# A change to a kernel

A Trainium2 kernel in Tile for eight cores. Each change is traced through the code before it is run; then its result is given, and at the end why.

## The inputs

From the reference program:

~~~python
kernel_name = 'mk_xattn_ffn_d1_seqx_r4_fa5268'
~~~

The reference program's inputs, by name, type and shape, before any split over the cores:

~~~text
x: bfloat16 [16, 512, 256]
ctx_768: bfloat16 [16, 1601, 192]
L0_xattn_Wq: bfloat16 [256, 256]
L0_xattn_Wk: bfloat16 [192, 256]
L0_xattn_Wv: bfloat16 [192, 256]
L0_xattn_Wo: bfloat16 [256, 256]
L0_xattn_bo: bfloat16 [256]
L0_ffn_w_gate: bfloat16 [704, 256]
L0_ffn_w_up: bfloat16 [704, 256]
L0_ffn_w_down: bfloat16 [256, 704]
~~~

## The kernel

This version passes the check below.

~~~python
from concourse import mybir
import concourse.bass as bass
from concourse.masks import make_identity
A = mybir.AluOpType
AF = mybir.ActivationFunctionType
AX = mybir.AxisListType
F32 = mybir.dt.float32
BF = mybir.dt.bfloat16
I32 = mybir.dt.int32
PSUM = bass.MemoryType.PSUM
B = 2
N = 512
M = 1601
NCH = 13
MT = 65
D = 256
C = 192
FF = 704
def input_shard_spec():
    core = ("core_a", "core_b", "hbm")
    return {"x": (core, None, None), "ctx_768": (core, None, None)}
def elems(ap):
    n = 1
    for s in ap.shape[1:]:
        n *= s
    return n
class Meter:
    def __init__(self, eng, cost, key, rate):
        self.eng, self.cost, self.key, self.rate = eng, cost, key, rate
    def __getattr__(self, name):
        fn = getattr(self.eng, name)
        def call(*args, **kw):
            out = kw.get("out", args[0] if args else None)
            aps = [a for a in (out, kw.get("in_"), kw.get("in0"), kw.get("in1")) if hasattr(a, "shape")]
            self.cost[self.key] += self.rate(name, out, aps)
            return fn(*args, **kw)
        return call
def dve_rate(name, out, aps):
    n = max(elems(a) for a in aps)
    bf = all(a.dtype == BF for a in aps)
    if name == "reciprocal":
        r = 8.3
    elif name in ("tensor_copy", "tensor_scalar", "memset"):
        r = 0.3 if bf else 0.6
    elif name == "tensor_tensor":
        r = 0.55 if bf else 1.04
    else:
        r = 1.04
    return 0.09 + n * r * 1e-3
def pool_rate(name, out, aps):
    return 0.1 + max(elems(a) for a in aps) * 2.1e-3
def pe_rate(name, out, aps):
    return elems(out)
class Kern:
    def __init__(self, tc, ins, outs):
        self.tc, self.nc, self.ins, self.out = tc, tc.nc, ins, outs[0]
        self.cost = dict(dve=0.0, pool=0.0, pe=0, m=0)
        self.V = Meter(tc.nc.vector, self.cost, "dve", dve_rate)
        self.G = Meter(tc.nc.gpsimd, self.cost, "pool", pool_rate)
        self.T = Meter(tc.nc.tensor, self.cost, "pe", pe_rate)
    def quant(self, src, P, F, dst, pre, pool, sfx=""):
        w, V, G = self.work, self.V, self.G
        nb = F // 16
        blk = lambda ap: ap.rearrange("p (b k) -> p b k", k=16)
        bc = lambda ap: ap.unsqueeze(2).to_broadcast([P, nb, 16])
        am = w.tile([P, nb], F32, name="q_am", tag="q_am" + sfx, bufs=1 if sfx else 2)
        sc = w.tile([P, nb], F32, name="q_sc", tag="q_sc" + sfx, bufs=1 if sfx else 2)
        r = w.tile([P, nb], F32, name="q_r", tag="q_r" + sfx, bufs=1 if sfx else 2)
        v = w.tile([P, F], F32, name="q_v", tag="q_v" + sfx, bufs=1 if sfx else 2)
        e = w.tile([P, F], I32, name="q_e", tag="q_e" + sfx, bufs=1)
        m = w.tile([P, F], BF, name="q_m", tag="q_m" + sfx, bufs=1 if sfx else 2)
        t = w.tile([P, F], BF, name="q_t", tag="q_t" + sfx, bufs=1 if sfx else 2)
        q = w.tile([P, F], BF, name="q_q", tag="q_q" + sfx, bufs=1 if sfx else 2)
        V.tensor_reduce(out=am[:], in_=blk(src), axis=AX.X, op=A.max, apply_absolute_value=True)
        V.tensor_scalar(out=sc[:], in0=am[:], scalar1=pre / 6.0, scalar2=1e-12, op0=A.mult, op1=A.max)
        V.reciprocal(out=r[:], in_=sc[:])
        V.tensor_scalar(out=r[:], in0=r[:], scalar1=pre * (1.0 - 2.0 ** -20), scalar2=None, op0=A.mult)
        (G if pool > 0 else V).tensor_tensor(out=blk(v[:]), in0=blk(src), in1=bc(r[:]), op=A.mult)
        yield "np"
        V.tensor_scalar(out=e[:], in0=v[:].bitcast(I32), scalar1=0x7F800000, scalar2=None, op0=A.bitwise_and)
        V.tensor_scalar(out=m[:], in0=e[:].bitcast(F32), scalar1=1.0, scalar2=96.0, op0=A.max, op1=A.mult)
        (G if pool > 1 or pool < 0 else V).tensor_tensor(out=t[:], in0=v[:], in1=m[:], op=A.add)
        yield "np"
        V.tensor_tensor(out=q[:], in0=t[:], in1=m[:], op=A.subtract)
        (G if pool > 2 else V).tensor_tensor(out=blk(dst), in0=blk(q[:]), in1=bc(sc[:]), op=A.mult)
    def consts(self):
        nc, k = self.nc, self.keep
        self.ident_b = k.tile([128, 128], BF, name="ident_b")
        self.ident_f = k.tile([128, 128], F32, name="ident_f")
        self.mhalf = k.tile([128, 4], F32, name="mhalf")
        self.wz = k.tile([128, 512], BF, name="wz")
        nc.vector.memset(self.wz[:], 0.0)
        make_identity(nc, self.ident_b[:])
        nc.gpsimd.memset(self.mhalf[:], -0.5)
    def load(self):
        nc, k, ins = self.nc, self.keep, self.ins
        self.xs, self.cs = [], []
        for b in range(B):
            self.xs.append(k.tile([128, 4, D], BF, name=f"xs{b}"))
            self.cs.append(k.tile([128, NCH, C], BF, name=f"cs{b}"))
        self.wq_r = k.tile([128, 2, D], BF, name="wq_r")
        self.wk_r = k.tile([128, 2, D], BF, name="wk_r")
        self.wv = k.tile([128, 2, D], BF, name="wv")
        self.wo = k.tile([128, 2, D], BF, name="wo")
        self.bo = k.tile([128, D], BF, name="bo")
        def ld_x(b, eng):
            eng.dma_start(out=self.xs[b][:], in_=ins["x"][b].rearrange("(t p) d -> p t d", p=128))
        def ld_c(b, eng, eng2):
            src = ins["ctx_768"][b][0:1536].rearrange("(p c) k -> p c k", c=12)
            for i, e in ((0, eng), (1, eng2)):
                e.dma_start(out=self.cs[b][:, 6 * i:6 * i + 6, :], in_=src[:, 6 * i:6 * i + 6, :])
            eng2.dma_start(out=self.cs[b][0:MT, 12, :], in_=ins["ctx_768"][b][1536:M])
        ld_x(0, nc.sync)
        ld_c(0, nc.scalar, nc.sync)
        nc.scalar.dma_start(out=self.wk_r[:, 0, :], in_=ins["L0_xattn_Wk"][0:128])
        nc.scalar.dma_start(out=self.wk_r[64:128, 1, :], in_=ins["L0_xattn_Wk"][128:C])
        nc.sync.dma_start(out=self.wq_r[:], in_=ins["L0_xattn_Wq"][:, :].rearrange("(k p) e -> p k e", p=128))
        nc.scalar.dma_start(out=self.wv[:, 0, :], in_=ins["L0_xattn_Wv"][0:128])
        nc.scalar.dma_start(out=self.wv[64:128, 1, :], in_=ins["L0_xattn_Wv"][128:C])
        ld_x(1, nc.sync)
        ld_c(1, nc.sync, nc.sync)
        nc.sync.dma_start(out=self.wo[:], in_=ins["L0_xattn_Wo"][:, :].rearrange("(k p) e -> p k e", p=128))
        nc.sync.dma_start(out=self.bo[:], in_=ins["L0_xattn_bo"][:].unsqueeze(0).to_broadcast([128, D]))
        self.wg_r = k.tile([128, 6, D], BF, name="wg_r")
        self.wu_r = k.tile([128, 6, D], BF, name="wu_r")
        self.wd_r = k.tile([128, 2, FF], BF, name="wd_r")
        for t, nm in ((self.wg_r, "L0_ffn_w_gate"), (self.wu_r, "L0_ffn_w_up")):
            nc.sync.dma_start(out=t[:, 0:5, :], in_=ins[nm][0:640].rearrange("(i p) k -> p i k", p=128))
            nc.sync.dma_start(out=t[0:64, 5, :], in_=ins[nm][640:FF])
        nc.sync.dma_start(out=self.wd_r[:], in_=ins["L0_ffn_w_down"][:, :].rearrange("(i p) k -> p i k", p=128))
    def pads(self):
        nc, k = self.nc, self.keep
        self.wq = k.tile([128, 2, 8, 32], BF, name="wq")
        self.wk = k.tile([128, 2, 8, 32], BF, name="wk")
        self.va = [k.tile([128, NCH, 16, 17], BF, name=f"va{b}") for b in range(B)]
        nc.vector.memset(self.wk[:], 0.0)
        nc.vector.memset(self.wq[:], 0.0)
        nc.vector.memset(self.wk_r[0:64, 1, :], 0.0)
        nc.vector.memset(self.wv[0:64, 1, :], 0.0)
        nc.vector.memset(self.kT[0][:, 0:2, 1600:NCH * 128], 0.0)
        nc.gpsimd.memset(self.va[0][:, :, :, 16:17], 1.0)
        nc.gpsimd.tensor_copy(out=self.wk[:, 0, :, 0:16], in_=self.wk_r[:, 0, 0:128].rearrange("p (h d) -> p h d", d=16))
        nc.gpsimd.tensor_copy(out=self.wk[64:128, 1, :, 0:16], in_=self.wk_r[64:128, 1, 0:128].rearrange("p (h d) -> p h d", d=16))
    def late_pads(self):
        nc = self.nc
        for i in range(2):
            nc.vector.tensor_scalar(out=self.wq[:, i, :, 0:16], in0=self.wq_r[:, i, 0:128].rearrange("p (h d) -> p h d", d=16),
                                    scalar1=0.25, scalar2=None, op0=A.mult)
    def ln(self, src, P, T, dst, tag):
        nc, w = self.nc, self.work
        st = w.tile([128, 4, 6], F32, name="ln_st" + tag, tag="ln_st" + tag)
        mv = w.tile([128, 4, 2], F32, name="ln_mv" + tag, tag="ln_mv" + tag)[:, 0:T]
        rs = w.tile([128, 4], F32, name="ln_rs" + tag, tag="ln_rs" + tag)[:, 0:T]
        for t in range(T):
            self.V.bn_stats(out=st[:, t, :], in_=src(t))
        for t in range(T):
            self.V.bn_aggr(out=mv[:, t, :], in_=st[:, t, :])
        self.V.tensor_scalar(out=rs, in0=mv[:, :, 1], scalar1=1e-5, scalar2=None, op0=A.add)
        self.G.tensor_tensor(out=rs, in0=rs, in1=self.mhalf[:, 0:T], op=A.pow)
        yield "np"
        for t in range(T):
            self.V.tensor_scalar(out=dst(t), in0=src(t), scalar1=mv[:, t, 0:1], scalar2=rs[:, t:t + 1],
                                    op0=A.subtract, op1=A.mult)
    def evict(self, out, in_):
        self.ev += 1
        if self.ev % 2 and self.startup:
            self.nc.scalar.copy(out=out, in_=in_)
        else:
            self.V.tensor_copy(out=out, in_=in_)
    def ps_m(self, shape, dt):
        self.cost["m"] += 1
        return self.psm_cur.tile(shape, dt, name="pm", tag="m")
    def ctx_T(self, b):
        nc, k = self.nc, self.keep
        cT0, cT1 = self.cT[b] = (self.work.tile([128, M], BF, name="cT0", tag="cT0", bufs=1),
                                 self.work.tile([128, M], BF, name="cT1", tag="cT1", bufs=1))
        for part, (dst, w0, pw) in enumerate(((cT0, 0, 128), (cT1, 64, 128))):
            for c0 in range(0, NCH, 8):
                ps = self.ps_m([128, 1024], BF)
                tot = 0
                for c in range(c0, min(NCH, c0 + 8)):
                    mm = 128 if c < 12 else MT
                    self.T.transpose(ps[0:pw, (c - c0) * 128:(c - c0) * 128 + mm], self.cs[b][0:mm, c, w0:w0 + pw],
                                        self.ident_b[0:mm, 0:mm])
                    tot += mm
                self.evict(dst[0:pw, c0 * 128:c0 * 128 + tot], ps[0:pw, 0:tot])
                yield "go"
        yield
    def x_T(self, b, t0, nt):
        w = self.work
        xn = w.tile([128, 4, D], BF, name="xn", tag="xn", bufs=1)[:, 0:nt, :]
        if b not in self.xT:
            self.xT[b] = w.tile([128, 2, N], BF, name="xT", tag="xT", bufs=1)
        yield from self.ln(lambda t: self.xs[b][:, t0 + t, :], 128, nt, lambda t: xn[:, t, :], "1")
        yield
        ps = self.ps_m([128, 1024], BF)
        for kk in range(2):
            for t in range(nt):
                self.T.transpose(ps[:, (kk * nt + t) * 128:(kk * nt + t + 1) * 128], xn[:, t, kk * 128:(kk + 1) * 128], self.ident_b[:])
        self.evict(self.xT[b][:, :, t0 * 128:(t0 + nt) * 128], ps[:, 0:256 * nt].rearrange("p (k n) -> p k n", k=2))
        yield
    def k01(self, m0):
        mw = min(512, M - m0)
        for g in range(2):
            ps = self.ps_m([128, 512], F32)
            for i in range(2):
                self.T.matmul(ps[:, 0:mw], lhsT=self.wk[:, i, 4 * g:4 * g + 4, :], rhs=self.cT[0][i][:, m0:m0 + mw], start=i == 0, stop=i == 1)
            self.evict(self.kT[0][:, g, m0:m0 + mw], ps[:, 0:mw])
            self.ready.add(("k", 0, g, m0 // 512))
            yield "go"
    def q01(self, n0):
        ps = self.ps_m([128, 512], F32)
        for g in range(2):
            for kk in range(2):
                self.T.matmul(ps[:, g * 256:(g + 1) * 256], lhsT=self.wq[:, kk, 4 * g:4 * g + 4, :], rhs=self.xT[0][:, kk, n0:n0 + 256],
                              start=kk == 0, stop=kk == 1)
        for g in range(2):
            if n0 == 0:
                self.qT[0][g] = self.keep.tile([128, N], BF, name=f"qT0{g}")
            self.evict(self.qT[0][g][:, n0:n0 + 256], ps[:, g * 256:(g + 1) * 256])
            self.ready.add(("q", 0, g, n0 // 256))
        yield "go"
    def qk2(self, b, hf):
        nc, k, w = self.nc, self.keep, self.work
        cT, xT = self.cT[b], self.xT[b]
        kst = w.tile([128, M], BF, name="kst", tag="kst", bufs=1)
        qst = w.tile([128, N], BF, name="qst", tag="qst", bufs=1)
        for g in (2 * hf, 2 * hf + 1):
            self.G.memset(self.kT[b][:, g, :], 0.0)
            qt = self.qT[b][g] = k.tile([128, N], BF, name=f"qT{b}{g}")
            self.G.memset(qt[:], 0.0)
        ps = self.ps_m([128, N], F32)
        for kk in range(2):
            self.T.matmul(ps[:], lhsT=self.wq_r[:, kk, 128 * hf:128 * hf + 128], rhs=xT[:, kk, :], start=kk == 0, stop=kk == 1)
        self.V.tensor_scalar(out=qst[:], in0=ps[:], scalar1=0.25, scalar2=None, op0=A.mult)
        for g in (2 * hf, 2 * hf + 1):
            qt = self.qT[b][g]
            for j in range(4):
                r = 64 * (g % 2) + 16 * j
                nc.sync.dma_start(out=qt[32 * j:32 * j + 16, :], in_=qst[r:r + 16, :])
        yield "go"
        for m0, mw in ((0, 512), (512, 512), (1024, 512), (1536, MT)):
            ps = self.ps_m([128, 512], F32)
            for i in range(2):
                self.T.matmul(ps[:, 0:mw], lhsT=self.wk_r[:, i, 128 * hf:128 * hf + 128], rhs=cT[i][:, m0:m0 + mw], start=i == 0, stop=i == 1)
            self.evict(kst[:, m0:m0 + mw], ps[:, 0:mw])
            if m0 < 1536:
                yield "go"
        for g in (2 * hf, 2 * hf + 1):
            for j in range(4):
                r = 64 * (g % 2) + 16 * j
                nc.sync.dma_start(out=self.kT[b][32 * j:32 * j + 16, g, 0:M], in_=kst[r:r + 16, :])
            self.ready.update([("q", b, g, 0), ("q", b, g, 1)] + [("k", b, g, i) for i in range(4)])
        yield "go"
    def vproj(self, b, c1=0):
        nc = self.nc
        cT0, cT1 = self.cT[b]
        for c0 in range(c1, NCH, 2):
            nc2 = min(2, NCH - c0)
            ps = self.ps_m([128, 512], F32)
            for c in range(c0, c0 + nc2):
                mm = 128 if c < 12 else MT
                o = (c - c0) * D
                self.T.matmul(ps[0:mm, o:o + D], lhsT=cT0[:, c * 128:c * 128 + mm], rhs=self.wv[:, 0, :], start=True, stop=False)
                self.T.matmul(ps[0:mm, o:o + D], lhsT=cT1[:, c * 128:c * 128 + mm], rhs=self.wv[:, 1, :], start=False, stop=True)
            mm = 128 if c0 < 12 else MT
            self.evict(self.va[b][0:mm, c0:c0 + nc2, :, 0:16].rearrange("p c h d -> p (c h) d"),
                       ps[0:mm, 0:D * nc2].rearrange("p (h d) -> p h d", d=16))
            self.ready.update(("v", b, c) for c in range(c0, c0 + nc2))
            yield "go"
    def phase(self, b, n0, W):
        per = 512 // W
        for sg in range(4 // per):
            pairs = [(sg * per + gl, c) for c in range(NCH) for gl in range(per)]
            for i in range(NCH):
                for j in range(4):
                    yield dict(b=b, n0=n0, W=W, j=j, pairs=pairs[i * per:(i + 1) * per], first=i == 0, last=i == NCH - 1, sg=sg)
    def scores(self, un, u, warm=0):
        nc = self.nc
        nb = 3 - u % 2
        s = self.pss.tile([128, 512 * nb], F32, name=f"s{nb}", tag=f"s{nb}")
        W = un[0]["W"]
        for _ in range(warm):
            nc.tensor.matmul(s[:, 0:512], lhsT=self.wz[:, 0:128], rhs=self.wz[:], start=True, stop=True)
        for q in range(512 // W):
            for i, bk in enumerate(un):
                r = slice(32 * bk["j"], 32 * bk["j"] + 32)
                g, c = bk["pairs"][q]
                nc.tensor.matmul(s[:, i * 512 + q * W:i * 512 + (q + 1) * W], lhsT=self.kT[bk["b"]][r, g, c * 128:c * 128 + 128],
                                 rhs=self.qT[bk["b"]][g][r, bk["n0"]:bk["n0"] + W], start=True, stop=True)
        return s
    def exp(self, un, s):
        p = self.pp.tile([128, 1536], BF, name="p", tag="p")
        self.nc.scalar.activation(out=p[:, 0:512 * len(un)], in_=s[:, 0:512 * len(un)], func=AF.Exp)
        return p
    def av4(self, grp):
        nc = self.nc
        W = grp[0][0]["W"]
        per = 512 // W
        for q in range(per):
            for bk, p, i in grp:
                j, b = bk["j"], bk["b"]
                g, c = bk["pairs"][q]
                mm = 128 if c < 12 else MT
                gl = g % per
                nc.tensor.matmul(self.o[32 * j:32 * j + 17, gl * W:(gl + 1) * W], lhsT=self.va[b][0:mm, c, 4 * g + j, :],
                                 rhs=p[0:mm, i * 512 + q * W:i * 512 + (q + 1) * W], start=bk["first"] and q == 0, stop=c == NCH - 1,
                                 skip_group_check=True)
        bk = grp[-1][0]
        if bk["last"]:
            self.norm_a(bk)
            return bk
    def norm_a(self, bk):
        bk["os"] = os = self.work.tile([128, 512], F32, name="os", tag="os", bufs=1)
        self.nc.vector.tensor_copy(out=os[:], in_=self.o[:])
    def norm_b(self, bk):
        nc, w, os = self.nc, self.work, bk["os"]
        b, W, sg = bk["b"], bk["W"], bk["sg"]
        ps = self.ps_m([128, 512], F32)
        for t in range(4):
            nc.tensor.transpose(ps[:, t * 128:(t + 1) * 128], os[:, t * 128:(t + 1) * 128], self.ident_f[:])
        v = ps[:].rearrange("p (t h e) -> p t h e", t=4, h=4)
        rc = w.tile([128, 4, 4], F32, name="rc", tag="rc")
        nc.vector.reciprocal(out=rc[:], in_=v[:, :, :, 16])
        nt = W // 128
        per = 512 // W
        for gl in range(per):
            g = sg * per + gl
            t0 = bk["n0"] // 128
            for tl in range(nt):
                i = gl * nt + tl
                nc.vector.tensor_tensor(out=self.on[b][:, t0 + tl, 64 * g:64 * g + 64].rearrange("p (h d) -> p h d", d=16),
                                        in0=v[:, i, :, 0:16], in1=rc[:, i, :].unsqueeze(2).to_broadcast([128, 4, 16]), op=A.mult)
        yield
    def w_quant(self, k):
        src = (self.wg_r, self.wu_r)[k]
        for i0, ni, P in ((0, 2, 128), (2, 2, 128), (4, 1, 128), (5, 1, 64)):
            ap = src[0:P, i0:i0 + ni, :].rearrange("p i k -> p (i k)")
            yield from self.quant(ap, P, ni * D, ap, 1.0, 3)
            yield "np"
        ap = self.wd_r[:, k, :]
        yield from self.quant(ap, 128, FF, ap, 1.0, 3)
        yield "np"
        self.wq_left -= 1
    def w_T(self):
        nc, k = self.nc, self.keep
        self.wgT = k.tile([128, 2, FF], BF, name="wgT")
        self.wuT = k.tile([128, 2, FF], BF, name="wuT")
        self.wdT = k.tile([128, 6, D], BF, name="wdT")
        self.G.memset(self.wdT[64:128, 5, :], 0.0)
        while self.wq_left:
            yield "wait"
        for src, dst in ((self.wg_r, self.wgT), (self.wu_r, self.wuT)):
            for kk in range(2):
                ps = self.ps_m([128, 1024], BF)
                for i in range(6):
                    P = 128 if i < 5 else 64
                    self.T.transpose(ps[:, i * 128:i * 128 + P], src[0:P, i, kk * 128:(kk + 1) * 128], self.ident_b[0:P, 0:P])
                self.V.tensor_copy(out=dst[:, kk, :], in_=ps[:, 0:FF])
                yield "go"
        for c0, nch in ((0, 4), (4, 2)):
            ps = self.ps_m([128, 1024], BF)
            for c in range(c0, c0 + nch):
                P = 128 if c < 5 else 64
                for i in range(2):
                    self.T.transpose(ps[0:P, (c - c0) * 256 + i * 128:(c - c0) * 256 + i * 128 + 128],
                                        self.wd_r[:, i, c * 128:c * 128 + P], self.ident_b[:])
            nf = 4 if c0 == 0 else 1
            self.V.tensor_copy(out=self.wdT[:, c0:c0 + nf, :].rearrange("p c d -> p (c d)"), in_=ps[:, 0:256 * nf])
            if c0:
                self.V.tensor_copy(out=self.wdT[0:64, 5, :], in_=ps[0:64, 256:512])
            yield "go"
        yield
        self.wt_done = True
    def ffn(self, b, t0, nt):
        w, V, G, T = self.work, self.V, self.G, self.T
        flat = lambda ap: ap.rearrange("p t d -> p (t d)")
        psb = self.ps_m([128, 1024], BF)
        for i in range(nt):
            for kk in range(2):
                T.transpose(psb[:, i * 256 + kk * 128:i * 256 + (kk + 1) * 128], self.on[b][:, t0 + i, kk * 128:(kk + 1) * 128], self.ident_b[:])
        oT = w.tile([128, 4, 128], BF, name="oT", tag="oT")[:, 0:2 * nt, :]
        V.tensor_copy(out=flat(oT), in_=psb[:, 0:256 * nt])
        xb = w.tile([128, 2, D], F32, name="xb", tag="xb")[:, 0:nt, :]
        G.tensor_tensor(out=xb, in0=self.xs[b][:, t0:t0 + nt, :], in1=self.bo[:].unsqueeze(1).to_broadcast([128, nt, D]), op=A.add)
        yield
        ps = self.ps_m([128, 512], F32)
        for i in range(nt):
            for kk in range(2):
                T.matmul(ps[:, i * D:(i + 1) * D], lhsT=oT[:, 2 * i + kk, :], rhs=self.wo[:, kk, :], start=kk == 0, stop=kk == 1)
        x1 = w.tile([128, 2, D], F32, name="x1", tag="x1")[:, 0:nt, :]
        V.tensor_tensor(out=flat(x1), in0=ps[:, 0:D * nt], in1=flat(xb), op=A.add)
        h0 = w.tile([128, 2, D], F32, name="h0", tag="h0")[:, 0:nt, :]
        yield from self.ln(lambda i: x1[:, i, :], 128, nt, lambda i: h0[:, i, :], "2")
        hq = w.tile([128, 2, D], BF, name="hq", tag="hq")[:, 0:nt, :]
        yield from self.quant(flat(h0), 128, nt * D, flat(hq), 1.0, 0, "f")
        yield
        psb = self.ps_m([128, 1024], BF)
        for i in range(nt):
            for kk in range(2):
                T.transpose(psb[:, i * 256 + kk * 128:i * 256 + (kk + 1) * 128], hq[:, i, kk * 128:(kk + 1) * 128], self.ident_b[:])
        hT = w.tile([128, 4, 128], BF, name="hT", tag="hT")[:, 0:2 * nt, :]
        V.tensor_copy(out=flat(hT), in_=psb[:, 0:256 * nt])
        yield
        gT = w.tile([128, 2, 6, 128], BF, name="gT", tag="gT")[:, 0:nt]
        left = [nt]
        self.put(*[self.glu(b, t0, nt, i, hT, gT, x1, left) for i in range(nt)])
    def glu(self, b, t0, nt, i, hT, gT, x1, left):
        w, V, G, T = self.work, self.V, self.G, self.T
        flat = lambda ap: ap.rearrange("p t d -> p (t d)")
        while not self.wt_done:
            yield "wait"
        h2 = w.tile([128, FF], F32, name="h2", tag="h2")
        for f0 in range(0, FF, 256):
            fw = min(256, FF - f0)
            ps = self.ps_m([128, 512], F32)
            for o0, wT in ((0, self.wgT), (256, self.wuT)):
                for kk in range(2):
                    T.matmul(ps[:, o0:o0 + fw], lhsT=hT[:, 2 * i + kk, :], rhs=wT[:, kk, f0:f0 + fw], start=kk == 0, stop=kk == 1)
            yield "hold"
            th = w.tile([128, 256], F32, name="th", tag="th")
            self.nc.scalar.activation(out=th[:, 0:fw], in_=ps[:, 0:fw], func=AF.Tanh, scale=0.5)
            w1 = w.tile([128, 256], F32, name="w1", tag="w1")
            V.scalar_tensor_tensor(out=w1[:, 0:fw], in0=th[:, 0:fw], scalar=1.0, in1=ps[:, 0:fw], op0=A.add, op1=A.mult)
            V.tensor_tensor(out=h2[:, f0:f0 + fw], in0=w1[:, 0:fw], in1=ps[:, 256:256 + fw], op=A.mult)
            yield "go" if f0 + 256 < FF else "np"
        gq = w.tile([128, 768], BF, name="gq", tag="gq")
        G.memset(gq[:, FF:768], 0.0)
        yield from self.quant(h2[:], 128, FF, gq[:, 0:FF], 0.5, 0 if self.tail else 2)
        yield
        psb = self.ps_m([128, 1024], BF)
        for c in range(6):
            T.transpose(psb[:, c * 128:(c + 1) * 128], gq[:, c * 128:(c + 1) * 128], self.ident_b[:])
        V.tensor_copy(out=gT[:, i].rearrange("p i n -> p (i n)"), in_=psb[:, 0:768])
        left[0] -= 1
        if left[0]:
            return
        yield
        ps = self.ps_m([128, 512], F32)
        for i in range(nt):
            for c in range(6):
                T.matmul(ps[:, i * D:(i + 1) * D], lhsT=gT[:, i, c, :], rhs=self.wdT[:, c, :], start=c == 0, stop=c == 5)
        V.tensor_tensor(out=flat(self.mine[b][:, t0:t0 + nt, :]), in0=ps[:, 0:D * nt], in1=flat(x1), op=A.add)
        self.ready.update((b, t) for t in range(t0, t0 + nt))
        yield
    def gather(self, b, t0, nt):
        nc, tc = self.nc, self.tc
        mine, every = self.mine[b][:, t0:t0 + nt, :], self.every.tile([128, 8, nt * D], BF, name="every", tag="every")
        with tc.collective(replica_groups=[list(range(8))], shared_outs=[every[:]], sems=1) as cc:
            (recv,) = cc.sems
            cc.remote_dma_broadcast_einops(every[:], mine.rearrange("p t d -> p (t d)"), remote_sem=recv, repeat="R p f -> S p R f")
            cc.wait_inc(recv, 16, acquire=[every[:]])
        ov = self.out[:, :, :].rearrange("(r b) (t p) d -> b p r t d", b=B, p=128)[b]
        ev = every[:].rearrange("p r (t d) -> p r t d", t=nt)
        for r in range(8):
            nc.sync.dma_start(out=ov[:, r, t0:t0 + nt], in_=ev[:, r])
    def drain(self, gen):
        for _ in gen:
            pass
    def main(self):
        nc = self.nc
        stream = []
        for b, n0, W in ((0, 0, 256), (0, 256, 256), (1, 0, 256), (1, 256, 128), (1, 384, 128)):
            stream += list(self.phase(b, n0, W))
        units = []
        while stream:
            nb = 2 if len(units) % 2 else 3
            while any(a["W"] != stream[0]["W"] for a in stream[:nb]):
                nb -= 1
            units.append(stream[:nb])
            stream = stream[nb:]
        class Job:
            def __init__(self, gen):
                self.gen, self.ready, self.name = gen, 0.0, gen.__name__
                self.np = gen.__name__ == "w_quant"
        def chain(*gens):
            for g in gens:
                yield from g
        queue, active, held = [], [], []
        clk = dict(now=0.0, dve=0.0, pool=0.0, mi=0, cols=0)
        mfree = [0.0, 0.0]
        cost = self.cost
        def put(*gens):
            queue.extend(Job(g) for g in gens)
        self.put = put
        def advance(job):
            cost.update(dve=0.0, pool=0.0, pe=0, m=0)
            try:
                r = next(job.gen)
            except StopIteration:
                r = "end"
            t = clk["now"]
            if cost["dve"]:
                t = clk["dve"] = max(t, clk["dve"]) + cost["dve"]
            if cost["pool"]:
                t = clk["pool"] = max(t, clk["pool"]) + cost["pool"]
            job.np = r == "np"
            job.ready = t + (0.6 if cost["dve"] or cost["pool"] else 0.0) - (0.8 if job.np else 0.0)
            for _ in range(cost["m"]):
                mfree[clk["mi"] % len(mfree)] = job.ready
                clk["mi"] += 1
            clk["cols"] += cost["pe"]
            return r
        def step(limit, only_np=False):
            for job in list(queue):
                n = sum(j.name == job.name for j in active)
                if job.name == "ffn" and (n or self.wq_left) or job.name == "glu" and n > 1:
                    continue
                queue.remove(job)
                active.append(job)
            for job in list(active):
                if job in held or job.ready > clk["now"]:
                    continue
                if not job.np and (only_np or mfree[clk["mi"] % len(mfree)] > clk["now"]):
                    continue
                if clk["dve"] > clk["now"] + limit:
                    return False
                active.remove(job)
                r = advance(job)
                if r == "hold":
                    held.append(job)
                    job.mi = (clk["mi"] - 1) % len(mfree)
                    mfree[job.mi] = 1e9
                if r == "go":
                    job.ready = 0.0
                if r != "end":
                    active.append(job)
                if r != "wait":
                    return True
            return False
        def post():
            for job in list(held):
                held.remove(job)
                advance(job)
                clk["now"] += 0.27
                mfree[job.mi] = job.ready
        def need(un, av):
            for bk in un:
                for g, c in bk["pairs"]:
                    keys = [("v", bk["b"], c)] if av else [("q", bk["b"], g, bk["n0"] // 256), ("k", bk["b"], g, c // 4)]
                    while any(k not in self.ready for k in keys):
                        late.append(clk["now"])
                        advance(first)
        def scores(u, warm=0):
            need(units[u], False)
            return self.scores(units[u], u, warm)
        late = []
        def ones():
            self.G.memset(self.va[1][:, :, :, 16:17], 1.0)
            self.G.tensor_copy(out=self.ident_f[:], in_=self.ident_b[:])
            yield "go"
        put(chain(self.k01(512), self.v0, self.k01(1024), self.k01(1536), ones(), self.x_T(0, 2, 2), self.qk2(0, 1), self.q01(256),
                  self.x_T(1, 0, 4), self.ctx_T(1), self.qk2(1, 0), self.qk2(1, 1), self.vproj(1)))
        first = queue[0]
        put(self.w_quant(0), self.w_quant(1), self.w_T())
        nu = len(units)
        ss = {0: scores(0), 1: scores(1)}
        ps = {}
        norms = []
        pend = []
        def av():
            while len(pend) >= 4:
                grp = pend[:4]
                del pend[:4]
                need([x[0] for x in grp], True)
                done = self.av4(grp)
                if done is not None:
                    clk["dve"] = max(clk["dve"], clk["now"]) + 0.6
                    norms.append(done)
                    return
        def norm(end=False):
            if not norms or not end and norms[0]["n0"] + norms[0]["W"] == N and norms[0]["b"] == 1:
                return False
            done = norms.pop()
            self.drain(self.norm_b(done))
            clk["dve"] = max(clk["dve"], clk["now"]) + 1.5
            mfree[clk["mi"] % len(mfree)] = clk["dve"]
            clk["mi"] += 1
            clk["cols"] += 512
            t0, nt = done["n0"] // 128, done["W"] // 128
            if done["sg"] == nt - 1:
                put(self.ffn(done["b"], t0, nt))
                if nt == 2 or end:
                    put(self.gath_gen(done["b"], 0 if t0 == 0 else 2, 2))
            return True
        def exp(u):
            clk["now"] += 0.1 + 0.45 * len(units[u])
            p = self.exp(units[u], ss.pop(u))
            pend.extend((bk, p, i) for i, bk in enumerate(units[u]))
        for u in range(0, nu, 2):
            exp(u)
            if u + 2 < nu:
                ss[u + 2] = scores(u + 2)
            av()
            post()
            near = any(bk["last"] for x in units[u + 1:u + 4] for bk in x)
            if u % 10 == 0: print("S", u, {k: round(v, 1) for k, v in clk.items()}, [round(x, 1) for x in mfree], [(j.gen.__name__, round(j.ready, 1)) for j in active], len(held), len(queue))
            if first in active and not near:
                step(1.2)
            while step(0.0 if near else 1.2, True):
                pass
            if u + 1 < nu:
                exp(u + 1)
            if u + 3 < nu:
                ss[u + 3] = scores(u + 3, warm=min(2, max(0, -(-(1350 - clk["cols"]) // 512))))
            clk["cols"] = 0
            norm()
            while clk["cols"] < 1300 and step(0.0 if near else 1.2):
                pass
            while step(0.0 if near else 1.2, True):
                pass
        while pend:
            norm()
            av()
        def finish():
            self.tail = True
            mfree[:] = [clk["now"]] * 5
            clk["mi"] = 0
            norm(True)
            while active or queue:
                clk["now"] += 0.2
                post()
                while step(1.0):
                    pass
            print('late', len(late), late[:5], late[-5:], 'now', clk['now'])
        return finish
    def gath_gen(self, b, t0, nt):
        while any((b, t) not in self.ready for t in range(t0, t0 + nt)):
            yield "wait"
        self.gather(b, t0, nt)
        yield
    def run(self):
        tc = self.tc
        with (
            tc.tile_pool(name="keep", bufs=1) as self.keep,
            tc.tile_pool(name="work", bufs=2) as self.work,
            tc.tile_pool(name="pp", bufs=5) as self.pp,
            tc.tile_pool(name="every", bufs=2) as self.every,
            tc.tile_pool(name="pso", bufs=1, space=PSUM) as self.pso,
            tc.tile_pool(name="psm", bufs=2, space=PSUM) as self.psm,
        ):
            k = self.keep
            self.ev = 0
            self.ready = set()
            self.wt_done = False
            self.wq_left = 2
            self.qT, self.cT, self.xT = [{}, {}], {}, {}
            self.kT = [k.tile([128, 4, NCH * 128], BF, name=f"kT{b}") for b in range(B)]
            self.mine = [k.tile([128, 4, D], BF, name=f"mine{b}") for b in range(B)]
            self.on = [k.tile([128, 4, D], BF, name=f"on{b}") for b in range(B)]
            self.o = self.pso.tile([128, 512], F32, name="o")
            self.startup = True
            self.tail = False
            E = mybir.EngineType
            with tc.manual_schedule(engines={E.PE, E.Activation, E.DVE, E.Pool}):
                self.load()
                self.consts()
                with tc.tile_pool(name="pst", bufs=5, space=PSUM) as self.psm_cur:
                    for _ in range(13):
                        ps = self.ps_m([128, 512], F32)
                        self.nc.tensor.matmul(ps[:], lhsT=self.wz[:, 0:128], rhs=self.wz[:], start=True, stop=True)
                    self.pads()
                    self.nc.vector.memset(self.o[:], 0.0)
                    xt = self.x_T(0, 0, 2)
                    next(xt)
                    self.late_pads()
                    ct = self.ctx_T(0)
                    for _ in range(4):
                        next(ct)
                    next(xt)
                    self.drain(ct)
                    self.drain(self.k01(0))
                    self.drain(xt)
                    self.drain(self.q01(0))
                    self.v0 = self.vproj(0)
                    next(self.v0)
                self.startup = False
                self.psm_cur = self.psm
                with tc.tile_pool(name="pss", bufs=1, space=PSUM, reuse_waits="tile") as self.pss:
                    finish = self.main()
                with tc.tile_pool(name="pst2", bufs=5, space=PSUM, reuse_waits="tile") as self.psm_cur:
                    finish()
def kernel(tc, ins, outs):
    Kern(tc, ins, outs).run()
~~~

## The check

Each version is built for the chip and then run in the instruction-level simulator with its race detector on. The run must end, and the outputs must be finite and agree with the reference within bounds. A version can fail by a data race, a semaphore race, a deadlock, NaN or inf, wrong values, a read of memory that it has not written, or a refusal by the build. The simulator fills memory that was never written with NaN and refuses most reads of bytes that still belong to an earlier tile. Tile gives a tile its slot at its first write; tiles of one tag take their slots in the order in which the code first writes them, while other ready work may be reordered; a deadlock over slots is found when the kernel is built. The race detector takes semaphore waits and drains, with what follows from them, as order. Queue order serves between TensorE's matmuls and transposes, except in the row-tile case below; on another engine it does not order a compute instruction's write after an earlier compute instruction's read, whatever the distance. It also counts as data races, when nothing orders them, two engines on one PSUM bank and 32-partition quadrant, reads included; two matmuls from different row tiles of one tiling mode into one bank and quadrant; and two Pool instructions in which different Q7 cores both read or both write the same 16 partitions, the cores being counted from each operand's start partition. A wait on an engine's compute instruction covers its earlier compute instructions. Most reads of SBUF or PSUM bytes last written under another tensor's name are refused, padding included.

## Change 1, to the kernel above

~~~diff
--- before.py
+++ after.py
@@ -226,6 +226,8 @@
         kst = w.tile([128, M], BF, name="kst", tag="kst", bufs=1)
         qst = w.tile([128, N], BF, name="qst", tag="qst", bufs=1)
         for g in (2 * hf, 2 * hf + 1):
+            if g in self.qT[b]:
+                continue
             self.G.memset(self.kT[b][:, g, :], 0.0)
             qt = self.qT[b][g] = k.tile([128, N], BF, name=f"qT{b}{g}")
             self.G.memset(qt[:], 0.0)
@@ -504,6 +506,8 @@
         def step(limit, only_np=False):
             for job in list(queue):
                 n = sum(j.name == job.name for j in active)
+                if job.name == "w_quant" and clk["now"] < 20:
+                    continue
                 if job.name == "ffn" and (n or self.wq_left) or job.name == "glu" and n > 1:
                     continue
                 queue.remove(job)
@@ -513,8 +517,8 @@
                     continue
                 if not job.np and (only_np or mfree[clk["mi"] % len(mfree)] > clk["now"]):
                     continue
-                if clk["dve"] > clk["now"] + limit:
-                    return False
+                if clk["dve"] > clk["now"] + (limit if job is first or first not in active else limit - 0.6):
+                    continue
                 active.remove(job)
                 r = advance(job)
                 if r == "hold":
@@ -524,7 +528,7 @@
                 if r == "go":
                     job.ready = 0.0
                 if r != "end":
-                    active.append(job)
+                    active.insert(0 if job is first else len(active), job)
                 if r != "wait":
                     return True
             return False
@@ -549,7 +553,19 @@
             self.G.memset(self.va[1][:, :, :, 16:17], 1.0)
             self.G.tensor_copy(out=self.ident_f[:], in_=self.ident_b[:])
             yield "go"
-        put(chain(self.k01(512), self.v0, self.k01(1024), self.k01(1536), ones(), self.x_T(0, 2, 2), self.qk2(0, 1), self.q01(256),
+        def vs(n):
+            for _ in range(n):
+                next(self.v0)
+                yield "go"
+        def setup():
+            for g in (2, 3):
+                self.G.memset(self.kT[0][:, g, :], 0.0)
+                self.qT[0][g] = self.keep.tile([128, N], BF, name=f"qT0{g}")
+                self.G.memset(self.qT[0][g][:], 0.0)
+            self.G.memset(self.va[1][:, :, :, 16:17], 1.0)
+            self.G.tensor_copy(out=self.ident_f[:], in_=self.ident_b[:])
+        setup()
+        put(chain(self.k01(512), vs(2), self.k01(1024), self.x_T(0, 2, 2), vs(1), self.qk2(0, 1), vs(1), self.k01(1536), self.v0, self.q01(256),
                   self.x_T(1, 0, 4), self.ctx_T(1), self.qk2(1, 0), self.qk2(1, 1), self.vproj(1)))
         first = queue[0]
         put(self.w_quant(0), self.w_quant(1), self.w_T())
~~~

### Trace

1. The diff, hunk by hunk.
 - `qk2`: skips the zeroing and allocation of `qT[b][g]` and the zeroing of `kT[b][:, g, :]` when `g in self.qT[b]`.
 - `step`, queue loop: holds back `w_quant` while `clk["now"] < 20`.
 - `step`, DVE test: `return False` becomes `continue`. The limit shrinks by 0.6 for other jobs while `first` is active.
 - `active.insert`: `first` goes to index 0, others to the end.
 - Chain: `vs`, `setup` and `setup()` are added and `ones()` is dropped from the chain. The order changes to k01(512), vs(2), k01(1024), x_T(0,2,2), vs(1), qk2(0,1), vs(1), k01(1536), v0, q01(256), then the batch 1 work. Buffers written by `setup` are `kT[0]`, `qT0{2,3}`, `va[1]` and `ident_f`; the reordered chain also takes PSUM tag `m`.

2. Is each skipped write replaced? For batch 0, `setup` runs for g = 2, 3: `memset(self.kT[0][:, g, :], 0.0)`, a tile `qT0{g}`, and its memset. `qk2(0,1)` has hf = 1, so its groups are 2 and 3, both present, and it skips. It then runs `qt = self.qT[b][g]` before the DMA, so no stale `qt` is used. For batch 1, `self.qT[1]` is `{}`: hf = 0 creates 0, 1 and hf = 1 creates 2, 3. Groups 0 and 1 of batch 0 come from `q01(0)`, which ran before `main`. Names and shapes match the old ones, and the keep pool gets one tile of each name, so no bytes are added.

3. Does zeroing kT[0] in `setup` destroy projected keys? `k01(0)` wrote g = 0, 1, columns 0:512. `setup` touches only g = 2, 3 across all 1664 columns. The scatter DMA `kT[b][32*j:32*j+16, g, 0:M]` is traced later and overlaps the memset, so Tile orders it behind. Rows 16:32 of each strip and columns 1601:1664 stay zero. For g = 0, 1 the pad memset `1600:NCH*128` is traced in `pads`, before `k01(1536)` writes 1536:1601. Column 1600 is overwritten by the later write, as intended.

4. `va[1]` ones and `ident_f`: `setup` writes both, and its body matches `ones()`. `ident_b` was built in `consts`. The first reader of `ident_f` is `norm_b`, far later. `vproj(1)` fills columns 0:16 of each head. For c = 12 only rows 0:65 are filled and `av4` reads `0:mm` with mm = 65. Closed.

5. `vs` and `v0` trips. `vproj(0)` has c0 = 0, 2, ..., 12, seven yields. Startup takes c0 = 0. `vs(2)` takes 2 and 4, `vs(1)` takes 6, the second `vs(1)` takes 8, and `self.v0` takes 10 and 12. No `next` inside `vs` meets exhaustion, which would raise RuntimeError. All thirteen `("v",0,c)` keys are set.

6. Do the rotating inputs survive the new order? `cT0`, `cT1`, `xT`, `xn`, `kst`, `qst` have bufs=1.
 - `cT[0]` is read by k01(512), k01(1024), qk2(0,1), k01(1536) and v0, all before `ctx_T(1)` allocates.
 - `xT[0]` needs all 512 columns in `qk2(0,1)`. Startup gives 0:256, and `x_T(0,2,2)` precedes qk2.
 - `q01(256)` reads `xT[0]` before `x_T(1,0,4)` reallocates.
 - `xn` from x_T(0,2,2) is released before x_T(1) writes it.
 No reader is left behind a new owner.

7. Is a key missing when scores run? `need` loops `advance(first)` until the keys are there. Unit 0 needs ("q",0,0..1,0) and ("k",0,0..1,0), both from startup. In phase (0,0,256), sg = 0 reaches c = 12 after 48 blocks (about 24 in model time), needing `k01(1536)`. In sg = 1 the ("q",0,2..3,0) keys come from qk2(0,1). Phase n0 = 256 needs ("q",0,g,1), from `q01(256)` and qk2. Every key has a producer in the chain, so the loop ends.

8. Can `need` bypass `mfree` while a glu is held? That would be serious. With two `m` slots, an eviction placed on DVE ahead of the held glu's `w1`/`h2` could wait on a slot that those operations release. Holds require `wt_done`, which follows both w_quants. Those start at 20 or later and carry roughly 15 of Pool work each, and the first ffn is put at about 51. The chain has about 46 steps in all and `qk2(1,0)` ends at step 34. Its deadline is the first batch 1 score, near model time 102, about 40 loop trips away. Each trip not marked near calls `step(1.2)` at least once, then `step` again until 1300 columns, and `first` now stands at index 0. The change makes the chain earlier, so `need` should not fire in that window. The estimate is by model, not an exact replay, so some risk stays.

9. Can `norm()` meet two held slots? Between `post()` and `norm()` only one full `step` runs. The others are `only_np`, while a glu reaches `"hold"` from non-np states. One held slot A leaves `mi` pointing at B, which `norm_b` takes. Later `step`s see `mfree` = 1e9 on A. `post()` comes after the next exp, and that exp's scores were issued earlier on PE, so `tanh` is not stuck behind blocked work.

10. Does the reordering of jobs starve a slot? `w_quant` pairs share `q_v`, `q_m`, `q_t`, `q_q` with bufs 2. `q_e` has one buffer but is written and read inside one advance. Non-first jobs still append to the end, so they alternate as before; the DVE test is equal among them, so `continue` does not prefer one. `"glu" and n > 1` caps glus at two, and they begin after the weight work is over. ffn waits on `wq_left`; delay until 20 leaves the weights ready around 55 to 65. Later ffns arrive about 50 apart for the first three, so `x1` and `hT` (two buffers) are not over-claimed by this shift.

11. Does the 20 gate deadlock the loop? `w_T` returns `"wait"` until `wq_left` is 0. `clk["now"]` rises with every exp, passing 20 early. `while step(...)` ends since `"wait"` does not return True.

12. Pool legality and neighbours: the memsets and the copy in `setup` touch SBUF only and start at partition 0, so core k covers the same 16 partitions in each. They write disjoint tiles or groups. `ident_f` reads `ident_b`, whose writes in `make_identity` are not shown; the same copy stood in `ones`, and Tile's tracking supplies the dependency. The Trainium skill's GPSIMD page warns that consecutive Pool instructions do not bar one core from reading what another wrote. Here the copy keeps each partition on its own core. The next offset operation is the memset of `wdT[64:128]`, whose code this change leaves alone.

13. PSUM: no new shape or tag. Allocation order of `m` follows code order, and the evictions stay on DVE through `evict` after `startup` is False.

14. Weighing: no certain fault was met. The riskiest new access is the `kT[0]` / `qT0{2,3}` zeroing moved ahead of the scatter; `if g in self.qT[b]: continue` plus Tile's overlap order close it. The remaining risk is a slot deadlock from the shifted job timing (steps 8 and 10). The forecast is that the version will pass.

Verdict before the run: it passes the check (chance of passing: 85 in 100).

### Result

The version deadlocked.

~~~text
concourse.bass_interp.DeadlockException: Deadlock detected!
Tile x1_3839 (needed by I-3840, InstTensorTensor from kernel.py::36) is waiting for a slot of tag 'x1' (without tag= or offset=, a tile's tag is its name) of pool 'work' (bufs=2); all of that tag's slots are held by x1_2357, x1_3111.
Tile pm_4059 (needed by I-4060, InstMatmult from kernel.py::36) is waiting for a slot of tag 'm' of pool 'psm' (bufs=2); all of that tag's slots are held by pm_3836, pm_3849.
If the tiles on a line above must be live at the same time, raise bufs= for their tag or give some of them another tag.
Core 0, ins I-3845, InstBNStats from kernel.py::36 deadlocked waiting for instruction I-3840, InstTensorTensor from kernel.py::36 to complete in instruction I-3845
Core 0, ins I-3846, InstBNStatsAggregate from kernel.py::36 deadlocked waiting for instruction I-3845, InstBNStats from kernel.py::36 to complete in instruction I-3846
Core 0, ins I-3923, InstTensorScalarPtr from kernels/til
~~~

## Trying a fix

Tile `x1_3839`, written by I-3840, finds both `x1` slots held by `x1_2357` and `x1_3111`. `ffn` writes `x1`; its last read is the add into `self.mine` in the final `glu`. The `step` gate admits `ffn` when none is active, though a finished `ffn` keeps `x1` and `hT` for its queued glus, which also share `gT`. A third was therefore traced before either older add. DVE keeps program order, so those adds stay behind I-3840. `pm_3836`, likely its Wo product, stays held; with `pm_3849` it stops `pm_4059`. The last printed line is cut. The 20 gate and the limit lowered by 0.6 likely delayed weights and glus; step 10 assumed the old spacing. A repair must bound open ffns by two until that add, covering all three tags without adding memory or undoing the reorder.

~~~diff
--- before.py
+++ after.py
@@ -444,4 +444,5 @@
                 T.matmul(ps[:, i * D:(i + 1) * D], lhsT=gT[:, i, c, :], rhs=self.wdT[:, c, :], start=c == 0, stop=c == 5)
         V.tensor_tensor(out=flat(self.mine[b][:, t0:t0 + nt, :]), in0=ps[:, 0:D * nt], in1=flat(x1), op=A.add)
+        self.live -= 1
         self.ready.update((b, t) for t in range(t0, t0 + nt))
         yield
@@ -509,6 +510,8 @@
                 if job.name == "w_quant" and clk["now"] < 20:
                     continue
-                if job.name == "ffn" and (n or self.wq_left) or job.name == "glu" and n > 1:
+                if job.name == "ffn" and (n or self.wq_left or self.live > 1) or job.name == "glu" and n > 1:
                     continue
+                if job.name == "ffn":
+                    self.live += 1
                 queue.remove(job)
                 active.append(job)
@@ -661,4 +664,5 @@
             self.wt_done = False
             self.wq_left = 2
+            self.live = 0
             self.qT, self.cT, self.xT = [{}, {}], {}, {}
             self.kT = [k.tile([128, 4, NCH * 128], BF, name=f"kT{b}") for b in range(B)]
~~~

The count rises when an `ffn` leaves the queue and falls after its last `x1` read, so at most two `x1`, `hT` and `gT` are open. Glus behind a refused `ffn` still leave the queue, so the count can fall and `finish` can end. No space is added. The new risk is that later ffns move into the tail and meet another order of `m` slots, where a second deadlock could have been hidden. Chance of passing: 82 in 100.

The patched version passed the check.

The pass confirms that at most two open ffn groups close this deadlock; the patched version was not run on a chip. It cures the fault, and keeps the new chain order, the gate at 20 and the lowered limit. A later group's transposes and Wo product may no longer be traced early. No run separates which line delayed the glus. `need` still calls `advance(first)` past the `mfree` test, which timing alone protects.

## Why change 1 failed

The deciding rule comes from the message and the code: under `manual_schedule` a Vector write that needs a slot must not be traced before the reads that free it where those reads are on Vector too, or wait for later Vector work. Here the freeing read of `x1` is a Vector add, so the open owners of `x1` may not exceed its bufs. The kernel before change 1 had the same admission test in `step` and was protected by job timing, not by a count.

On a chip. The build stops while the instructions are being ordered, so no program exists and nothing reaches a chip.

The trace in hindsight. Step 10 went wrong: "Later ffns arrive about 50 apart for the first three, so `x1` and `hT` (two buffers) are not over-claimed by this shift." It gave arrival times but no finishing times, and treated the limit of two active glus as if it limited groups. An unfinished group may still have glus in the queue. The spacing also left out the fourth group, about 25 after the third, since a W=128 phase has 52 blocks rather than 104.

Step 8 saw that `first` would run earlier but drew only comfort from it: what `first` gains in `step`, the other jobs can lose. Step 14 named the zeroing of `kT[0]` and `qT0{2,3}` as the riskiest access, though its closing reasons hold; its mention of a slot deadlock pointed at the right kind of fault without the tag.

To carry over. When a change alters job priority or start times in a hand-ordered schedule, find for each rotating tag the last read in the later jobs. Where that read stands behind the next owner's first write in one queue, check by an admission test or an exact replay of the order, not by estimated arrival spacing, that the number of open owners stays within bufs.
